# A change to a kernel

A Trainium2 kernel in Tile for eight cores. Each change is traced through the code before it is run; then its result is given, and at the end why.

## The inputs

From the reference program:

~~~python
kernel_name = 'mk_hybrid_d1_jaxref_r8_86414c'
~~~

The reference program's inputs, by name, type and shape, before any split over the cores:

~~~text
L0_attn_a_x: bfloat16 [4, 1024, 256]
L0_attn_a_q_w: bfloat16 [256, 256]
L0_attn_a_q_b: bfloat16 [256]
L0_attn_a_k_w: bfloat16 [256, 256]
L0_attn_a_k_b: bfloat16 [256]
L0_attn_a_v_w: bfloat16 [256, 256]
L0_attn_a_v_b: bfloat16 [256]
L0_attn_a_o_w: bfloat16 [256, 256]
L0_attn_a_o_b: bfloat16 [256]
L0_attn_b_Wq: bfloat16 [256, 256]
L0_attn_b_bq: bfloat16 [256]
L0_attn_b_Wk: bfloat16 [256, 256]
L0_attn_b_bk: bfloat16 [256]
L0_attn_b_Wv: bfloat16 [256, 256]
L0_attn_b_bv: bfloat16 [256]
L0_attn_b_Wo: bfloat16 [256, 256]
L0_attn_b_bo: bfloat16 [256]
L0_ffn_sw1: bfloat16 [2, 256, 176]
L0_ffn_sb1: bfloat16 [2, 176]
L0_ffn_sw2: bfloat16 [2, 176, 256]
L0_ffn_sb2: bfloat16 [2, 256]
L0_ffn_rw1: bfloat16 [32, 256, 176]
L0_ffn_rb1: bfloat16 [32, 176]
L0_ffn_rw2: bfloat16 [32, 176, 256]
L0_ffn_rb2: bfloat16 [32, 256]
L0_ffn_router_w: bfloat16 [256, 32]
L0_ffn_router_b: bfloat16 [32]
~~~

## The kernel

This version passes the check below.

~~~python
import numpy as np
import ml_dtypes
import concourse.bass as bass
import concourse.tile as tile
from concourse import mybir
BF = mybir.dt.bfloat16
F32 = mybir.dt.float32
AF = mybir.ActivationFunctionType
OP = mybir.AluOpType
AX = mybir.AxisListType
NT = 44
GROUPS = ((0,), (1,), (2,), (3,))
ORDER = tuple((L, g) for L in range(2) for g in range(len(GROUPS)))
NEG = -1.0e30
BIG = 3.0e38
def input_shard_spec():
    return {"L0_attn_a_x": (("core_a", "core_b"), None, None)}
class Slots:
    def __init__(self):
        self.t = 0
        self.work = {}
        self.ready = {}
        self.busy_m = False
        self.f_until = 0
        self.p_until = 0
        self.pool_until = 0
    def at(self, dt, ph, fn):
        self.work.setdefault(self.t + dt, {}).setdefault(ph, []).append(fn)
    def mark(self, key, dt):
        self.ready[key] = self.t + dt
    def ok(self, key):
        return self.ready.get(key, 1 << 30) <= self.t
    def drive(self, procs, until=1 << 30):
        idle = 0
        while (procs or self.work) and self.t < until:
            for p in list(procs):
                try:
                    next(p)
                except StopIteration:
                    procs.remove(p)
            cur = self.work.get(self.t, {})
            idle = 0 if cur else idle + 1
            assert idle < 100, "no progress"
            for ph in range(8):
                for fn in cur.get(ph, ()):
                    fn()
            self.work.pop(self.t, None)
            self.t += 1
def _consts():
    bf = ml_dtypes.bfloat16
    loc = np.arange(512)
    half, r = loc // 64, loc % 64
    kk = np.arange(128)
    maskb = np.where(kk[None, :] <= kk[:, None], 0.0, NEG).astype(np.float32)
    feac = np.zeros((2, 16, 4, 2, 128), np.float32)
    fear = np.zeros((2, 16, 512), np.float32)
    for c in range(2):
        own = 128 * half + 64 * c + r
        par = 128 * half + 64 * (1 - c) + r
        lim_own = half
        lim_par = half + (1 if c == 0 else 0)
        for s, (key, lim) in enumerate(((own, lim_own), (par, lim_par))):
            k4 = key.reshape(4, 128)
            feac[c, 0, :, s, :] = (k4 // 256) * 256
            feac[c, 1, :, s, :] = k4 % 256
            for i in range(1, 9):
                feac[c, 1 + i, :, s, :] = lim.reshape(4, 128) == i
        fear[c, 0] = -((own // 256) * 256)
        fear[c, 1] = -(own % 256)
        for i in range(1, 9):
            fear[c, 1 + i] = np.where(half < i, NEG, 0.0)
    fsel = np.zeros((16, 2, 2, 128), np.float32)
    for hh in range(4):
        for f in range(10):
            for L in range(2):
                if f >= 2:
                    fsel[f, L, :, 32 * hh + 19 + f] = 1.0
                elif L == 0:
                    fsel[f, L, 0, 32 * hh + 16 + f] = 1.0
                    fsel[f, L, 1, 32 * hh + 18 + f] = 1.0
    cst = np.zeros((128, 4), np.float32)
    for hh in range(4):
        cst[32 * hh + 18 : 32 * hh + 21, 0] = 1.0
        cst[32 * hh + 16 : 32 * hh + 18, 1] = 1.0
        cst[32 * hh + 20, 2] = 1.0
    ident = np.eye(128, dtype=np.float32)
    bsel = np.zeros((128, 2, 128), np.float32)
    for p in range(128):
        bsel[p, p // 64, 32 * ((p % 64) // 16) + p % 16] = 1.0
    sel = np.zeros((128, 128), np.float32)
    for p in range(128):
        sel[p // 4, p] = 1.0
    return dict(
        maskqk=maskb.astype(bf),
        maskkq=np.ascontiguousarray(maskb.T).astype(bf),
        feac=feac.reshape(2, 16, 1024).astype(bf),
        fear=fear.astype(bf),
        fsel=fsel.reshape(16, 512).astype(bf),
        cst=cst,
        ident=ident.astype(bf),
        sel=sel.astype(bf),
        bsel=bsel.reshape(128, 256).astype(bf),
    )
def kernel(tc, ins, outs):
    nc = tc.nc
    out = outs[0]
    K = _consts()
    dr = {k: nc.inline_tensor(v, name="cst_" + k) for k, v in K.items()}
    pid_sp = nc.sync.partition_id()
    c_sp = pid_sp % 2
    pid_v = nc.vector.partition_id()
    from contextlib import ExitStack
    with ExitStack() as st:
        W = st.enter_context(tc.sbuf_pool(name="w", bufs=1))
        P = st.enter_context(tc.sbuf_pool(name="p", bufs=1))
        WK = st.enter_context(tc.sbuf_pool(name="wk", bufs=2))
        HP = st.enter_context(tc.sbuf_pool(name="hp", bufs=8))
        PS = st.enter_context(tc.psum_pool(name="ps", bufs=2))
        PM = st.enter_context(tc.psum_pool(name="pm", bufs=2))
        PE2 = st.enter_context(tc.psum_pool(name="pe2", bufs=2))
        PY = st.enter_context(tc.psum_pool(name="py", bufs=1))
        PO = st.enter_context(tc.psum_pool(name="po", bufs=1))
        def ps(shape, dt=F32):
            return PS.tile(shape, dt, name="s", tag="s")
        xv = ins["L0_attn_a_x"][0].rearrange("(m h s r) d -> s h r m d", m=4, h=2, s=2, r=64)
        NG = range(len(GROUPS))
        n_of = [len(ms) for ms in GROUPS]
        xa = [P.tile([128, 4, 256], BF, name=f"xa{s}") for s in range(2)]
        xb = [[xa[s][:, GROUPS[g][0] : GROUPS[g][0] + n_of[g], :] for s in range(2)] for g in NG]
        def xload(m0, m1):
            for s in range(2):
                idx = c_sp if s == 0 else 1 - c_sp
                if m1 - m0 == 1:
                    nc.sync.dma_start(out=xa[s][:, m0, :], in_=xv[bass.ds(idx, 1), :, :, m0, :][0])
                    continue
                for h in range(2):
                    nc.sync.dma_start(
                        out=xa[s][64 * h : 64 * h + 64, m0:m1, :],
                        in_=xv[bass.ds(idx, 1), h, :, m0:m1, :][0],
                    )
        def const(name, shape, dt, dyn=False, eng=None):
            t = W.tile(shape, dt, name="k_" + name)
            src = dr[name][bass.ds(c_sp, 1), :, :][0] if dyn else dr[name][:, :]
            (eng or nc.sync).dma_start(out=t[:], in_=src)
            return t
        I = lambda n: ins["L0_" + n]
        def wload(name, eng, perm=False):
            t = W.tile([128, 2, 256], BF, name="raw_" + name)
            pat = "(p k) c -> p k c" if perm else "(k p) c -> p k c"
            eng.dma_start(out=t[:], in_=I(name)[:, :].rearrange(pat, p=128))
            return t
        def bcast_load(ap, n, name):
            t = W.tile([128, n], BF, name=name)
            nc.sync.dma_start(out=t[:], in_=ap.unsqueeze(0).broadcast_to([128, n]))
            return t
        pads = {}
        for n in ("WCa", "WRa", "WCb", "WRb"):
            pads[n] = W.tile([128, 2, 4, 4, 32], BF, name=n)
        feac = W.tile([128, 1024], BF, name="feac")
        fear = W.tile([128, 512], BF, name="fear")
        fsel = W.tile([128, 512], BF, name="fsel")
        for t in (fsel, feac, fear):
            nc.vector.memset(t[:], 0.0)
        raw = {}
        warm = W.tile([128, 4], F32, name="warm")
        xload(0, 1)
        ident = const("ident", [128, 128], BF, eng=nc.scalar)
        for n in ("attn_a_q_w", "attn_a_k_w", "attn_a_v_w"):
            raw[n] = wload(n, nc.scalar)
        cst = const("cst", [128, 4], F32)
        bsel = const("bsel", [128, 256], BF)
        bb = W.tile([128, 4, 2], BF, name="bb")
        for i, n in enumerate(("attn_a_q_b", "attn_a_k_b", "attn_b_bk", "attn_b_bq")):
            nc.sync.dma_start(out=bb[:, i, :], in_=I(n)[:].rearrange("(k p) -> p k", p=128))
        nc.sync.dma_start(out=fsel[0:16, :], in_=dr["fsel"][:, :])
        nc.sync.dma_start(out=feac[0:16, :], in_=dr["feac"][bass.ds(c_sp, 1), :, :][0])
        nc.sync.dma_start(out=fear[0:16, :], in_=dr["fear"][bass.ds(c_sp, 1), :, :][0])
        nhalf = W.tile([128, 4], F32, name="nhalf")
        nc.gpsimd.memset(nhalf[:], -0.5)
        for n in ("WCa", "WRa"):
            nc.gpsimd.memset(pads[n][:], 0.0)
        nc.vector.memset(warm[:], 0.0)
        nc.scalar.activation(warm[:], warm[:], AF.Exp)
        maskqk = const("maskqk", [128, 128], BF)
        xload(1, 4)
        biasp = W.tile([128, 4, 4], F32, name="biasp")
        def mkbias():
            bp = ps([128, 2, 4, 2])
            for gg in range(2):
                nc.tensor.matmul(
                    bp[:, gg], bsel[:, 128 * gg : 128 * gg + 128], bb[:].rearrange("p i k -> p (i k)"),
                    start=(gg == 0), stop=True, skip_group_check=True,
                )
            bo = biasp[:].rearrange("p i (k gg) -> p gg i k", gg=2)
            for i, (sc, col) in enumerate(((0.25, 0), (1.0, 1), (0.25, 2), (1.0, 3))):
                nc.vector.tensor_scalar(
                    out=bo[:, :, i], in0=bp[:, :, i], scalar1=sc, scalar2=cst[:, col : col + 1], op0=OP.mult, op1=OP.add
                )
        maskkq = const("maskkq", [128, 128], BF)
        raw["attn_a_o_w"] = wload("attn_a_o_w", nc.sync)
        rw = W.tile([128, 2, 32], BF, name="rw")
        nc.sync.dma_start(out=rw[:], in_=I("ffn_router_w")[:, :].rearrange("(p k) c -> p k c", p=128))
        sel = const("sel", [128, 128], BF)
        vbc = W.tile([128, 2, 2], BF, name="vbc")
        for i, n in enumerate(("attn_a_v_b", "attn_b_bv")):
            nc.sync.dma_start(out=vbc[:, i, :], in_=I(n)[:].rearrange("(k p) -> p k", p=128))
        obb = [bcast_load(I("attn_a_o_b")[:], 256, "oba"), bcast_load(I("attn_b_bo")[:], 256, "obb")]
        W1 = W.tile([128, 2, 32, 176], BF, name="W1")
        W1f = W1[:].rearrange("p k e h -> p k (e h)")
        def W1R(t):
            return 128, lambda k: W1f[:, k, t : t + 44 * 127 + 1 : 44]
        W1s = W.tile([128, 2, 2, 176], BF, name="W1s")
        W2 = W.tile([128, NT, 256], BF, name="W2")
        W2s = W.tile([128, 3, 256], BF, name="W2s")
        B2 = W.tile([34, 256], BF, name="B2")
        nc.sync.dma_start(out=W1s[:], in_=I("ffn_sw1")[:, :, :].rearrange("e (p k) h -> p e k h", p=128))
        nc.sync.dma_start(out=W2s[:, 0:2, :], in_=I("ffn_sw2")[:, 0:128, :].rearrange("e p d -> p e d"))
        for e in range(2):
            nc.sync.dma_start(out=W2s[48 * e : 48 * e + 48, 2, :], in_=I("ffn_sw2")[e, 128:176, :])
        w0s = W.tile([128, 2, 176], BF, name="w0s")
        w0r = W.tile([128, 32], BF, name="w0r")
        w0 = W.tile([128, 32, 176], BF, name="w0")
        nc.sync.dma_start(out=w0s[:], in_=I("ffn_sw1")[:, 0, :].unsqueeze(0).broadcast_to([128, 2, 176]))
        nc.sync.dma_start(out=w0r[:], in_=I("ffn_router_w")[0, :].unsqueeze(0).broadcast_to([128, 32]))
        nc.sync.dma_start(out=B2[0:32, :], in_=I("ffn_rb2")[:, :])
        nc.sync.dma_start(out=B2[32:34, :], in_=I("ffn_sb2")[:, :])
        W1r = W.tile([128, 32, 2, 176], BF, name="W1r")
        for q in range(4):
            nc.sync.dma_start(
                out=W1r[:, 8 * q : 8 * q + 8, :, :].rearrange("p e k h -> p e (k h)"),
                in_=I("ffn_rw1")[8 * q : 8 * q + 8, :, :].rearrange("e (p k) h -> p e (k h)", p=128),
            )
            nc.sync.dma_start(
                out=w0[:, 8 * q : 8 * q + 8, :],
                in_=I("ffn_rw1")[8 * q : 8 * q + 8, 0, :].unsqueeze(0).broadcast_to([128, 8, 176]),
            )
        w2v = I("ffn_rw2")[:, :, :].rearrange("e h d -> (e h) d").rearrange("(p t) d -> p t d", t=NT)
        for tq in range(4):
            nc.sync.dma_start(out=W2[:, 11 * tq : 11 * tq + 11, :], in_=w2v[:, 11 * tq : 11 * tq + 11, :])
        for n in ("attn_b_Wq", "attn_b_Wk", "attn_b_Wv"):
            raw[n] = wload(n, nc.sync, perm=True)
        raw["attn_b_Wo"] = wload("attn_b_Wo", nc.sync)
        def transpose_w(n, perm=True):
            tps = ps([128, 2, 256], BF)
            for k in range(2):
                for o in range(2):
                    src = raw[n][:, o, k::2] if perm else raw[n][:, o, 128 * k : 128 * k + 128]
                    nc.tensor.transpose(tps[:, k, 128 * o : 128 * o + 128], src, ident[:])
            return tps
        def padded(src, scale, name, eng):
            t = pads[name]
            if name[2] == "b":
                nc.gpsimd.memset(t[:], 0.0)
            if eng is nc.scalar:
                for k in range(2):
                    nc.scalar.activation(
                        t[:, k, :, :, 0:16].rearrange("p g h d -> p (g h) d"),
                        src[:, k, :].rearrange("p (c d) -> p c d", d=16), AF.Copy, scale=scale,
                    )
                return t
            for k in range(2):
                (eng or nc.vector).tensor_scalar(
                    out=t[:, k, :, :, 0:16].rearrange("p g h d -> p (g h) d"),
                    in0=src[:, k, :].rearrange("p (c d) -> p c d", d=16),
                    scalar1=scale, scalar2=None, op0=OP.mult,
                )
            return t
        def plain(src, name):
            t = W.tile([128, 2, 256], BF, name=name)
            nc.scalar.copy(t[:], src[:])
            return t
        WC, WR, WV, WO = [None, None], [None, None], [None, None], [None, None]
        eps = 1e-5
        S = Slots()
        def ln_a(tiles):
            n = len(tiles)
            mv = WK.tile([128, n, 2], F32, name=f"mv{n}", bufs=3)
            for i, t in enumerate(tiles):
                bs = WK.tile([128, 6], F32, name="bs")
                nc.vector.bn_stats(out=bs[:], in_=t)
                nc.vector.bn_aggr(out=mv[:, i, :], in_=bs[:])
            rs = WK.tile([128, n], F32, name=f"rs{n}", bufs=3)
            nc.gpsimd.tensor_scalar(out=rs[:], in0=mv[:, :, 1], scalar1=eps, scalar2=0.0, op0=OP.add, op1=OP.add)
            nc.gpsimd.tensor_tensor(out=rs[:], in0=rs[:], in1=nhalf[:, 0:n], op=OP.pow)
            return mv, rs
        def ln_b(tiles, mvrs, one=False):
            mv, rs = mvrs
            xns = []
            for i, t in enumerate(tiles):
                xn = WK.tile([128, 256], BF, name="xn", bufs=6)
                nc.vector.tensor_scalar(
                    out=xn[:], in0=t, scalar1=mv[:, i, 0:1], scalar2=rs[:, i : i + 1],
                    op0=OP.subtract, op1=OP.mult,
                )
                if one:
                    nc.vector.memset(xn[:, 0:1], 1.0)
                xns.append(xn)
            return xns
        def ln_stats(tiles, one=False):
            return ln_b(tiles, ln_a(tiles), one)
        def fill(cnt):
            if S.f_until >= S.t + 5:
                return
            t = ps([128, 512])
            for _ in range(cnt):
                nc.tensor.matmul(t[:], ident[:], feac[:, 0:512], start=True, stop=True, skip_group_check=True)
        def ln_turn(xns, dst, copy=None):
            for i, xn in enumerate(xns):
                tp = ps([128, 2, 128], BF)
                for k in range(2):
                    nc.tensor.transpose(tp[:, k, :], xn[:, k::2], ident[:])
                (copy or nc.vector.tensor_copy)(dst[:, :, 128 * i : 128 * i + 128], tp[:])
        def ln_slots(tiles, dst, d, one=False):
            box = []
            S.at(0, 5, lambda: box.extend(ln_stats(tiles, one)))
            S.at(d, 5, lambda: ln_turn(box, dst))
        RT = [P.tile([128, 4, 4, 128], BF, name=f"RT{L}") for L in range(2)]
        CT = [P.tile([128, 4, 4, 2, 128], BF, name=f"CT{L}") for L in range(2)]
        V = [P.tile([128, 4, 2, 16, 17], BF, name=f"V{L}") for L in range(2)]
        NM = [P.tile([128, 4, 32], BF, name=f"NM{i}") for i in range(4)]
        nmi = [0]
        def proj_qd(L, g, qd, xO, xP):
            m0, n = GROUPS[g][0], n_of[g]
            crp = ps([128, 384])
            cpf = crp[:, 0:256]
            cp = cpf.rearrange("p (m s k) -> p m s k", m=n, s=2)
            rp = crp[:, 256:384]
            for k in range(2):
                for s, xs in enumerate((xO, xP)):
                    nc.tensor.matmul(
                        cp[:, :, s, :], WC[L][:, k, qd, :, :].rearrange("p h d -> p (h d)"), xs[:, k, :],
                        start=(k == 0 and s == 0), stop=(k == 1), skip_group_check=True,
                    )
            nc.tensor.matmul(
                cpf, fsel[:, 256 * L : 256 * L + 128], feac[:, 256 * m0 : 256 * (m0 + n)],
                start=False, stop=True, skip_group_check=True,
            )
            for k in range(2):
                nc.tensor.matmul(
                    rp, WR[L][:, k, qd, :, :].rearrange("p h d -> p (h d)"), xO[:, k, :],
                    start=False, stop=False, skip_group_check=True,
                )
            nc.tensor.matmul(
                rp, fsel[:, 256 * L + 128 : 256 * L + 256], fear[:, 128 * m0 : 128 * (m0 + n)], start=False, stop=True,
                skip_group_check=True,
            )
            nc.scalar.activation(
                CT[L][:, qd, m0 : m0 + n].rearrange("p m s k -> p (m s k)"), cpf,
                AF.Identity, bias=biasp[:, 2 * L, qd : qd + 1],
            )
            nc.scalar.activation(
                RT[L][:, qd, m0 : m0 + n, :].rearrange("p m q -> p (m q)"), rp,
                AF.Identity, bias=biasp[:, 2 * L + 1, qd : qd + 1],
            )
        def proj_v(L, g, i, xO, xP):
            m = GROUPS[g][i]
            vp = ps([128, 2, 256])
            for s, xs in enumerate((xO, xP)):
                for k in range(2):
                    nc.tensor.matmul(
                        vp[:, s, :], xs[:, k, 128 * i : 128 * i + 128], WV[L][:, k, :],
                        start=(s == 0 and k == 0), stop=(k == 1), skip_group_check=True,
                    )
            nc.scalar.copy(
                V[L][:, m, :, :, 0:16].rearrange("p s h d -> p (s h) d"),
                vp[:].rearrange("p s (h d) -> p (s h) d", d=16),
            )
        def project(L, g, xO, xP):
            for qd in range(4):
                S.at(0, 5, lambda qd=qd: proj_qd(L, g, qd, xO, xP))
                S.mark(("proj", L, g, qd), 1)
                S.p_until = S.t + 2
                yield
                if qd == 0:
                    for i in range(n_of[g]):
                        S.at(0, 5, lambda i=i: proj_v(L, g, i, xO, xP))
                        S.mark(("v", L, g), 1)
                        yield
        RM = {}
        mcount, ecount = [0], [0]
        def mbank():
            mcount[0] += 1
            if S.t >= S.f_until and mcount[0] % 3 == 0:
                return PY.tile([128, 512], F32, name="y", tag="y")
            return PM.tile([128, 512], F32, name="m", tag="m")
        def ebank():
            ecount[0] += 1
            if S.t >= S.f_until and S.t >= S.p_until and ecount[0] % 3 == 0:
                return ps([128, 512])
            return PE2.tile([128, 512], F32, name="e", tag="e")
        def max_pair(L, g, qd, m, ch, pair, box):
            nch = 1 if m < 2 else 2
            ncols = min(256 * (m + 1) - 512 * ch, 512)
            hs = (2 * pair, 2 * pair + 1)
            tiles = {}
            def mms():
                for hh in hs:
                    tiles[hh] = mbank()
                    nc.tensor.matmul(
                        tiles[hh][:, 0:ncols],
                        RT[L][32 * hh : 32 * hh + 32, qd, m, :],
                        CT[L][32 * hh : 32 * hh + 32, qd, 2 * ch : 2 * ch + ncols // 256].rearrange("p m s k -> p (m s k)"),
                        start=True, stop=True, skip_group_check=True,
                    )
            def red():
                if "mx" not in box:
                    box["mx"] = WK.tile([128, 4, nch], F32, name=f"mx{nch}", bufs=4)
                for hh in hs:
                    if ch == nch - 1:
                        nc.tensor.matmul(
                            tiles[hh][:, ncols - 256 : ncols - 128], ident[:], maskqk[:],
                            start=False, stop=True, skip_group_check=True,
                        )
                for hh in hs:
                    nc.vector.tensor_reduce(
                        out=box["mx"][:, hh, ch : ch + 1], in_=tiles[hh][:, 0:ncols], axis=AX.X, op=OP.max
                    )
            S.at(0, 0, mms)
            S.at(0, 1, red)
        def max_done(L, g, qd, i, box):
            m = GROUPS[g][i]
            def neg():
                nm = NM[nmi[0] % 4]
                nmi[0] += 1
                box["nm"] = nm
                mx = box["mx"]
                if m < 2:
                    nc.vector.tensor_scalar(
                        out=nm[:, :, 20], in0=mx[:, :, 0], scalar1=-1.0, scalar2=None, op0=OP.mult
                    )
                else:
                    nc.vector.tensor_reduce(out=nm[:, :, 20], in_=mx[:], axis=AX.X, op=OP.max, negate=True)
            def turn():
                if i == 0:
                    RM[L, g, qd] = WK.tile([128, 256], BF, name="rm", bufs=4)
                tp = ps([128, 128], BF)
                nc.tensor.transpose(tp[:], box["nm"][:].rearrange("p h d -> p (h d)"), ident[:])
                nc.vector.tensor_tensor(
                    out=RM[L, g, qd][:, 128 * i : 128 * i + 128], in0=RT[L][:, qd, m, :], in1=tp[:], op=OP.add
                )
            S.at(0, 1, neg)
            S.at(1, 5, turn)
        def proc_max():
            for L, g in ORDER:
                for qd in range(4):
                    while not S.ok(("proj", L, g, qd)):
                        S.busy_m = False
                        yield
                    S.busy_m = True
                    for i, m in enumerate(GROUPS[g]):
                        box = {}
                        nch = 1 if m < 2 else 2
                        for ch in range(nch):
                            for j in range(2):
                                max_pair(L, g, qd, m, ch, S.t % 2, box)
                                if ch == nch - 1 and j == 1:
                                    max_done(L, g, qd, i, box)
                                    if i == n_of[g] - 1:
                                        S.mark(("rm", L, g, qd), 2)
                                yield
            S.busy_m = False
        def exp_units(g):
            ms = GROUPS[g]
            units, cur, used = [], [], 0
            for km in range(ms[-1] + 1):
                i0 = next(i for i, m in enumerate(ms) if m >= km)
                nq = 128 * (len(ms) - i0)
                if used + 2 * nq > 512:
                    units.append(cur)
                    cur, used = [], 0
                cur.append((km, i0, nq, used))
                used += 2 * nq
            units.append(cur)
            return units
        def exp_pair(L, g, qd, unit, pair, ob):
            ms = GROUPS[g]
            hs = (2 * pair, 2 * pair + 1)
            total = unit[-1][3] + 2 * unit[-1][2]
            tiles, pts = {}, {}
            def mms():
                for hh in hs:
                    tiles[hh] = ebank()
                st = True
                for km, i0, nq, c0 in unit:
                    for s in range(2):
                        for hh in hs:
                            nc.tensor.matmul(
                                tiles[hh][:, c0 + s * nq : c0 + (s + 1) * nq],
                                CT[L][32 * hh : 32 * hh + 32, qd, km, s, :],
                                RM[L, g, qd][32 * hh : 32 * hh + 32, 128 * i0 : 128 * i0 + nq],
                                start=st, stop=True, skip_group_check=True,
                            )
                        st = False
            def ex():
                for km, i0, nq, c0 in unit:
                    if km in ms:
                        for hh in hs:
                            nc.tensor.matmul(
                                tiles[hh][:, c0 : c0 + 128], ident[:], maskkq[:], start=False, stop=True,
                                skip_group_check=True,
                            )
                for hh in hs:
                    pts[hh] = WK.tile([128, 512], BF, name=f"P{hh}", tag=f"P{hh}", bufs=3)
                    nc.scalar.activation(pts[hh][:, 0:total], tiles[hh][:, 0:total], AF.Exp)
            def pv():
                if not ob:
                    ob.append(PO.tile([128, 512], F32, name="o", tag="o"))
                    ob.append(True)
                for hh in hs:
                    h = 4 * qd + hh
                    for km, i0, nq, c0 in unit:
                        for i in range(i0, len(ms)):
                            for s in range(2):
                                c = c0 + s * nq + 128 * (i - i0)
                                nc.tensor.matmul(
                                    ob[0][:, 68 * i + 17 * hh : 68 * i + 17 * hh + 17], pts[hh][:, c : c + 128], V[L][:, km, s, h, :],
                                    start=ob[1], stop=True, skip_group_check=True,
                                )
                                ob[1] = False
            S.at(0, 0, mms)
            S.at(0, 1, ex)
            S.at(1, 3, pv)
        def norm(qd, ob, on, n):
            oq = ob[0][:, 0 : 68 * n].rearrange("p (i h d) -> p i h d", i=n, h=4)
            rec = WK.tile([128, n, 4, 1], F32, name=f"rec{n}")
            nc.vector.reciprocal(rec[:], oq[:, :, :, 16:17])
            nc.vector.tensor_tensor(
                out=on[:, :, 4 * qd : 4 * qd + 4, :], in0=oq[:, :, :, 0:16],
                in1=rec[:].broadcast_to([128, n, 4, 16]), op=OP.mult,
            )
        def out_turn(on, oTs, n):
            for i in range(n):
                tp = ps([128, 2, 128], BF)
                for k in range(2):
                    nc.tensor.transpose(
                        tp[:, k, :], on[:, i, 8 * k : 8 * k + 8, :].rearrange("p h d -> p (h d)"), ident[:]
                    )
                oT = WK.tile([128, 2, 128], BF, name="oT", bufs=4)
                nc.scalar.copy(oT[:], tp[:])
                oTs.append(oT)
        def out_proj(L, g, oTs):
            for i in range(n_of[g]):
                yp = ps([128, 256])
                for k in range(2):
                    nc.tensor.matmul(yp[:], oTs[i][:, k, :], WO[L][:, k, :], start=(k == 0), stop=(k == 1))
                nc.vector.tensor_tensor(out=X[g][:, i, :], in0=X[g][:, i, :], in1=yp[:], op=OP.add)
        def proc_exp():
            for L, g in ORDER:
                n = n_of[g]
                on = WK.tile([128, n, 16, 16], BF, name=f"on{n}")
                units = exp_units(g)
                for qd in range(4):
                    while not (S.ok(("rm", L, g, qd)) and S.ok(("v", L, g))):
                        yield
                    ob = []
                    for u in units:
                        for j in range(2):
                            exp_pair(L, g, qd, u, 1 - S.t % 2, ob)
                            if u is units[-1] and j == 1:
                                S.at(1, 3, lambda qd=qd, ob=ob, on=on, n=n: norm(qd, ob, on, n))
                                if qd == 3:
                                    oTs = []
                                    S.at(2, 1, lambda on=on, oTs=oTs, n=n: out_turn(on, oTs, n))
                                    S.at(2, 5, lambda L=L, g=g, oTs=oTs: out_proj(L, g, oTs))
                                    S.mark(("x", L, g), 2)
                            yield
        G = [P.tile([128, n_of[g], 34], BF, name=f"G{g}") for g in NG]
        def router(g, xT):
            n = n_of[g]
            lp = ps([128, n, 32])
            for i in range(n):
                for k in range(2):
                    nc.tensor.matmul(
                        lp[:, i, :], xT[:, k, 128 * i : 128 * i + 128], rw[:, k, :],
                        start=(i == 0 and k == 0), stop=(k == 1), skip_group_check=True,
                    )
            lg = WK.tile([128, n, 32], F32, name=f"lg{n}")
            nc.vector.tensor_copy(lg[:], lp[:])
            m8 = WK.tile([128, n, 8], F32, name=f"m8{n}")
            nmx = WK.tile([128, n], F32, name=f"nmx{n}")
            ex = WK.tile([128, n, 32], F32, name=f"ex{n}")
            sm = WK.tile([128, n], F32, name=f"sm{n}")
            for i in range(n):
                nc.vector.max(out=m8[:, i, :], in_=lg[:, i, :])
            nc.vector.tensor_scalar(out=nmx[:], in0=m8[:, :, 0], scalar1=-1.0, scalar2=None, op0=OP.mult)
            for i in range(n):
                nc.scalar.activation(ex[:, i, :], lg[:, i, :], AF.Exp, bias=nmx[:, i : i + 1])
                nc.vector.scalar_tensor_tensor(
                    out=ex[:, i, :], in0=lg[:, i, :], scalar=m8[:, i, 5:6], in1=ex[:, i, :],
                    op0=OP.is_ge, op1=OP.mult, accum_out=sm[:, i : i + 1],
                )
            nc.vector.reciprocal(sm[:], sm[:])
            for i in range(n):
                nc.vector.tensor_scalar(
                    out=G[g][:, i, 0:32], in0=ex[:, i, :], scalar1=sm[:, i : i + 1], scalar2=None, op0=OP.mult
                )
        GT, GB = {}, {}
        def gates(L, g):
            n = n_of[g]
            gp = ps([34, 128 * n], BF)
            for i in range(n):
                nc.tensor.transpose(gp[:, 128 * i : 128 * i + 128], G[g][:, i, :], ident[:])
            GT[L, g] = WK.tile([34, 128 * n], BF, name=f"gT{n}")
            nc.vector.tensor_copy(GT[L, g][:], gp[:])
        def gates2(L, g):
            n = n_of[g]
            gbp = ps([128, 128 * n])
            nc.tensor.matmul(gbp[:], sel[0:34, :], GT[L, g][:], start=True, stop=True)
            GB[L, g] = WK.tile([128, 128 * n], BF, name=f"gb{n}")
            nc.vector.tensor_copy(GB[L, g][:], gbp[:])
        def w1s(t):
            if t < 2:
                return 128, lambda k: W1s[:, t, k, 0:128]
            return 96, lambda k: W1x[:, k, :]
        def w2s(t):
            return (W2s[:, t, :], 128) if t < 2 else (W2s[0:96, 2, :], 96)
        def ffn(L, g, xT, xres, dst):
            fb = {}
            n = n_of[g]
            nq = 128 * n
            per = 4 // n
            jobs = [(lo, min(lo + per, 3), True) for lo in range(0, 3, per)]
            jobs += [(lo, lo + per, False) for lo in range(0, NT, per)]
            def yacc(i, lhsT, rhs):
                if "y" not in fb:
                    fb["y"] = PY.tile([128, n, 256], F32, name="y", tag="y")
                    fb["st"] = True
                nc.tensor.matmul(fb["y"][:, i, :], lhsT, rhs, start=fb["st"], stop=True, skip_group_check=True)
                fb["st"] = False
            def first(lo, hi, shared, hsb):
                hp = ps([128, per, nq])
                hs = HP.tile([128, per, nq], BF, name="hs", tag="hs")
                hsb.append(hs)
                w1f = w1s if shared else W1R
                for i, t in enumerate(range(lo, hi)):
                    kk, aps = w1f(t)
                    for k in range(2):
                        nc.tensor.matmul(
                            hp[0:kk, i, :], aps(k), xT[:, k, :],
                            start=(i == 0 and k == 0), stop=(k == 1), skip_group_check=True,
                        )
                if not shared:
                    nc.scalar.activation(hs[:], hp[:], AF.Relu)
                else:
                    full = min(hi, 2) - lo
                    if full > 0:
                        nc.scalar.activation(hs[:, 0:full, :], hp[:, 0:full, :], AF.Relu, scale=0.5)
                    if hi == 3:
                        nc.scalar.activation(hs[0:96, 2 - lo, :], hp[0:96, 2 - lo, :], AF.Relu, scale=0.5)
            def gate(hsb, eng):
                eng.tensor_tensor(
                    out=hsb[0][:], in0=hsb[0][:],
                    in1=GB[L, g][:].unsqueeze(1).broadcast_to([128, per, nq]), op=OP.mult,
                )
            def second(lo, hi, shared, hsb):
                for i, t in enumerate(range(lo, hi)):
                    w2, kk = w2s(t) if shared else (W2[:, t, :], 128)
                    for q in range(n):
                        yacc(q, hsb[0][0:kk, i, 128 * q : 128 * q + 128], w2)
            def bias2():
                for q in range(n):
                    yacc(q, GT[L, g][:, 128 * q : 128 * q + 128], B2[:, :])
            gslot = S.ready["gb", L, g]
            for j, (lo, hi, shared) in enumerate(jobs):
                hsb = []
                S.f_until = S.t + 5
                a = (lo, hi, shared, hsb)
                S.at(0, 2, lambda a=a: first(*a))
                if not shared:
                    eng = nc.vector if S.t < S.pool_until or (not S.busy_m and j % 3) else nc.gpsimd
                    S.at(max(0, gslot - S.t), 2, lambda hsb=hsb, eng=eng: gate(hsb, eng))
                    S.at(max(3, gslot + 2 - S.t), 4, lambda a=a: second(*a))
                else:
                    S.at(2, 4, lambda a=a: second(*a))
                if j == 4:
                    S.at(max(1, gslot - S.t), 4, bias2)
                if j == len(jobs) - 1:
                    def fin():
                        for q in range(n):
                            nc.vector.tensor_tensor(
                                out=dst[:, q, :], in0=xres[:, q, :], in1=fb["y"][:, q, :], op=OP.add
                            )
                    S.at(3, 4, fin)
                yield
        base = [None, None]
        def mkbase(L):
            if L == 0:
                WO[0] = plain(transpose_w("attn_a_o_w", perm=False), "WOa")
            else:
                WV[1], WO[1] = raw["attn_b_Wv"], raw["attn_b_Wo"]
            bp = ps([128, 256])
            for k in range(2):
                nc.tensor.matmul(
                    bp[:], vbc[:, L, k : k + 1].broadcast_to([128, 128]), WO[L][:, k, :], start=(k == 0), stop=(k == 1)
                )
            b_ = W.tile([128, 256], F32, name=f"base{L}")
            nc.vector.tensor_tensor(out=b_[:], in0=bp[:], in1=obb[L][:], op=OP.add)
            base[L] = b_
        X = [P.tile([128, n_of[g], 256], F32, name=f"X{g}") for g in NG]
        xO = [P.tile([128, 2, 128 * n_of[g]], BF, name=f"xO{g}") for g in NG]
        xP = [P.tile([128, 2, 128 * n_of[g]], BF, name=f"xP{g}") for g in NG]
        xF = [P.tile([128, 2, 128 * n_of[g]], BF, name=f"xF{g}") for g in NG]
        W1x = W.tile([128, 2, 96], BF, name="W1x")
        def late():
            for k in range(2):
                nc.gpsimd.tensor_tensor(out=rw[:, k, :], in0=rw[:, k, :], in1=w0r[:], op=OP.subtract)
                nc.gpsimd.tensor_tensor(out=W1s[:, :, k, :], in0=W1s[:, :, k, :], in1=w0s[:], op=OP.subtract)
            for e in range(2):
                nc.gpsimd.tensor_copy(W1x[:, :, 48 * e : 48 * e + 48], W1s[:, e, :, 128:176])
                nc.sync.dma_start(out=W1x[0:1, 0, 48 * e : 48 * e + 48], in_=I("ffn_sb1")[e, 128:176].unsqueeze(0))
            nc.sync.dma_start(out=rw[0:1, 0, :], in_=I("ffn_router_b")[:].unsqueeze(0))
            nc.sync.dma_start(out=W1s[0:1, :, 0, :], in_=I("ffn_sb1")[:, :].unsqueeze(0))
        def fold(q, k, eng):
            eng.tensor_tensor(
                out=W1[:, k, 4 * q : 4 * q + 4, :], in0=W1r[:, 4 * q : 4 * q + 4, k, :],
                in1=w0[:, 4 * q : 4 * q + 4, :], op=OP.subtract,
            )
            if k == 0:
                nc.sync.dma_start(
                    out=W1[0:1, 0, 4 * q : 4 * q + 4, :], in_=I("ffn_rb1")[4 * q : 4 * q + 4, :].unsqueeze(0)
                )
        def addbase(L, g):
            for mm in range(n_of[g]):
                nc.gpsimd.tensor_tensor(
                    out=X[g][:, mm, :], in0=(xb[g][0] if L == 0 else X[g])[:, mm, :], in1=base[L][:], op=OP.add
                )
        def exchange(g):
            with tc.collective(replica_groups=[list(range(8))], shared_outs=[ev[g][:]], sems=1) as cc:
                (recv,) = cc.sems
                cc.remote_dma_broadcast_einops(
                    ev[g][:], xO[g][:].rearrange("p k c -> p (k c)"), remote_sem=recv, repeat="R p f -> S p R f"
                )
                cc.wait_inc(recv, 16, acquire=[ev[g][:]])
            evq = ev[g][:].rearrange("p (b s) f -> p b s f", s=2)
            nc.vector.tensor_copy(
                xP[g][:].rearrange("p k c -> p (k c)"),
                evq[:, bass.ds(pid_v // 2, 1), bass.ds(1 - pid_v % 2, 1), :].rearrange("p a b f -> p (a b f)"),
            )
        ov = out[:, :, :].rearrange("b (m h c r) d -> b c h r m d", m=4, h=2, c=2, r=64)
        def output(g, yo):
            with tc.collective(replica_groups=[list(range(8))], shared_outs=[ev[g][:]], sems=1) as cc:
                (recv,) = cc.sems
                cc.remote_dma_broadcast_einops(
                    ev[g][:], yo[:].rearrange("p m c -> p (m c)"), remote_sem=recv, repeat="R p f -> S p R f"
                )
                cc.wait_inc(recv, 16, acquire=[ev[g][:]])
            for h in range(2):
                for c in range(2):
                    for i, m in enumerate(GROUPS[g]):
                        (nc.sync if c == 0 else nc.scalar).dma_start(
                            out=ov[:, c, h, :, m, :].rearrange("b r d -> r b d"),
                            in_=ev[g][64 * h : 64 * h + 64, c::2, 256 * i : 256 * i + 256],
                        )
        ev = [P.tile([128, 8, 256 * n_of[g]], BF, name=f"ev{g}") for g in NG]
        yo = [P.tile([128, n_of[g], 256], BF, name=f"yo{g}") for g in NG]
        def setup0():
            WC[0] = padded(transpose_w("attn_a_q_w"), 0.25, "WCa", None)
            WR[0] = padded(transpose_w("attn_a_k_w"), 1.0, "WRa", nc.scalar)
        def setup1():
            WV[0] = plain(transpose_w("attn_a_v_w"), "WVa")
        def padb():
            WC[1] = padded(raw["attn_b_Wk"], 0.25, "WCb", nc.gpsimd)
            WR[1] = padded(raw["attn_b_Wq"], 1.0, "WRb", nc.gpsimd)
        def xtiles(g):
            return [X[g][:, i, :] for i in range(n_of[g])]
        LNB = {}
        def proc_proj():
            def src(g, s):
                return [xb[g][s][:, i, :] for i in range(n_of[g])]
            def pre(g, stage):
                for s in range(2):
                    if stage == 0:
                        LNB[g, s] = ln_a(src(g, s))
                    elif stage == 1:
                        LNB[g, s] = ln_b(src(g, s), LNB[g, s])
                    else:
                        ln_turn(LNB[g, s], (xO, xP)[s][g], nc.scalar.copy if g == 0 and s else None)
            def begin():
                pre(0, 0)
                nc.gpsimd.memset(V[0][:, :, :, :, 16:17], 1.0)
                for t in NM:
                    nc.gpsimd.memset(t[:], 0.0)
                for t in G:
                    nc.gpsimd.memset(t[:, :, 32:34], 0.5)
                nc.gpsimd.memset(V[1][:, :, :, :, 16:17], 1.0)
                pre(0, 1)
                setup0()
                pre(0, 2)
                mkbias()
                setup1()
            S.at(0, 5, begin)
            for g in NG[1:]:
                for stage in range(3):
                    S.at((0, 2, 4, 6)[g] + stage, 5, lambda g=g, stage=stage: pre(g, stage))
            yield
            S.at(6, 5, lambda: mkbase(0))
            S.at(7, 6, lambda: [addbase(0, i) for i in NG])
            S.at(8, 6, late)
            pq = [(q, 0) for q in range(8)] + [(q, 1) for q in range(2)]
            for i, (q, k) in enumerate(pq):
                S.at(4 + i, 7, lambda q=q, k=k: fold(q, k, nc.gpsimd))
            for q in range(2, 8):
                S.at(8 + q, 7, lambda q=q: fold(q, 1, nc.vector))
            S.at(17, 7, padb)
            for g in NG:
                yield from project(0, g, xO[g], xP[g])
            S.at(0, 5, lambda: mkbase(1))
            yield
            for g in NG:
                while not S.ok(("xo", g)):
                    yield
                yield from project(1, g, xO[g], xP[g])
        def proc_ln():
            for L, g in ORDER:
                while not S.ok(("x", L, g)):
                    yield
                box = []
                S.at(0, 6, lambda g=g, box=box: box.append(ln_a(xtiles(g))))
                S.at(1, 1, lambda g=g, box=box: box.append(ln_b(xtiles(g), box[0], True)))
                S.at(1, 5, lambda g=g, box=box: (fill(6), ln_turn(box[1], xF[g])))
                S.at(2, 0, lambda: fill(2))
                S.at(2, 1, lambda g=g: router(g, xF[g]))
                S.at(3, 5, lambda L=L, g=g: gates(L, g))
                S.at(4, 1, lambda L=L, g=g: gates2(L, g))
                S.mark(("xf", L, g), 2)
                S.mark(("gb", L, g), 4)
        def proc_ffn():
            for L, g in ORDER:
                while not S.ok(("xf", L, g)):
                    yield
                yield from ffn(L, g, xF[g], X[g], X[g] if L == 0 else yo[g])
                if L == 0:
                    box = []
                    S.at(3, 5, lambda g=g, box=box: box.append(ln_a(xtiles(g))))
                    S.at(4, 1, lambda g=g, box=box: box.append(ln_b(xtiles(g), box[0])))
                    S.at(4, 5, lambda g=g, box=box: ln_turn(box[1], xO[g]))
                    S.at(4, 6, lambda g=g: exchange(g))
                    S.at(6, 6, lambda g=g: addbase(1, g))
                    S.mark(("xo", g), 9)
                    S.pool_until = S.t + 8
                else:
                    S.at(2, 6, lambda g=g: output(g, yo[g]))
        procs = [proc_max(), proc_exp(), proc_ln(), proc_ffn(), proc_proj()]
        with tc.manual_schedule(engines={mybir.EngineType.PE, mybir.EngineType.DVE, mybir.EngineType.Pool}):
            S.drive(procs, until=18)
        with tc.manual_schedule(engines={mybir.EngineType.PE}):
            S.drive(procs)
~~~

## The check

Each version is built for the chip and then run in the instruction-level simulator with its race detector on. The run must end, and the outputs must be finite and agree with the reference within bounds. A version can fail by a data race, a semaphore race, a deadlock, NaN or inf, wrong values, a read of memory that it has not written, or a refusal by the build. The simulator fills memory that was never written with NaN and refuses most reads of bytes that still belong to an earlier tile. Tile gives a tile its slot at its first write; tiles of one tag take their slots in the order in which the code first writes them, while other ready work may be reordered; a deadlock over slots is found when the kernel is built.

## Change 1, to the kernel above

~~~diff
--- before.py
+++ after.py
@@ -235,11 +235,12 @@
                 in_=I("ffn_rw1")[8 * q : 8 * q + 8, 0, :].unsqueeze(0).broadcast_to([128, 8, 176]),
             )
         w2v = I("ffn_rw2")[:, :, :].rearrange("e h d -> (e h) d").rearrange("(p t) d -> p t d", t=NT)
-        for tq in range(4):
-            nc.sync.dma_start(out=W2[:, 11 * tq : 11 * tq + 11, :], in_=w2v[:, 11 * tq : 11 * tq + 11, :])
-        for n in ("attn_b_Wq", "attn_b_Wk", "attn_b_Wv"):
-            raw[n] = wload(n, nc.sync, perm=True)
-        raw["attn_b_Wo"] = wload("attn_b_Wo", nc.sync)
+        def load2():
+            for tq in range(4):
+                nc.sync.dma_start(out=W2[:, 11 * tq : 11 * tq + 11, :], in_=w2v[:, 11 * tq : 11 * tq + 11, :])
+            for n in ("attn_b_Wq", "attn_b_Wk", "attn_b_Wv"):
+                raw[n] = wload(n, nc.sync, perm=True)
+            raw["attn_b_Wo"] = wload("attn_b_Wo", nc.sync)
         def transpose_w(n, perm=True):
             tps = ps([128, 2, 256], BF)
             for k in range(2):
@@ -417,6 +418,31 @@
                     )
             S.at(0, 0, mms)
             S.at(0, 1, red)
+        def max_quad(L, g, qd, box):
+            banks = []
+            def mms():
+                banks.extend((mbank(), mbank()))
+                for hh in range(4):
+                    c = 256 * (hh // 2)
+                    nc.tensor.matmul(
+                        banks[hh % 2][:, c : c + 256],
+                        RT[L][32 * hh : 32 * hh + 32, qd, 0, :],
+                        CT[L][32 * hh : 32 * hh + 32, qd, 0].rearrange("p s k -> p (s k)"),
+                        start=(hh < 2), stop=True, skip_group_check=True,
+                    )
+            def red():
+                box["mx"] = WK.tile([128, 4, 1], F32, name="mx1", bufs=4)
+                for hh in range(4):
+                    c = 256 * (hh // 2)
+                    nc.tensor.matmul(
+                        banks[hh % 2][:, c : c + 128], ident[:], maskqk[:], start=False, stop=True, skip_group_check=True
+                    )
+                for b in range(2):
+                    nc.vector.tensor_reduce(
+                        out=box["mx"][:, b::2, 0], in_=banks[b][:].rearrange("p (j c) -> p j c", j=2), axis=AX.X, op=OP.max
+                    )
+            S.at(0, 0, mms)
+            S.at(0, 1, red)
         def max_done(L, g, qd, i, box):
             m = GROUPS[g][i]
             def neg():
@@ -450,6 +476,12 @@
                     for i, m in enumerate(GROUPS[g]):
                         box = {}
                         nch = 1 if m < 2 else 2
+                        if m == 0:
+                            max_quad(L, g, qd, box)
+                            max_done(L, g, qd, i, box)
+                            S.mark(("rm", L, g, qd), 2)
+                            yield
+                            continue
                         for ch in range(nch):
                             for j in range(2):
                                 max_pair(L, g, qd, m, ch, S.t % 2, box)
@@ -520,6 +552,41 @@
             S.at(0, 0, mms)
             S.at(0, 1, ex)
             S.at(1, 3, pv)
+        def exp_quad(L, g, qd, ob):
+            banks, pts = [], []
+            def mms():
+                banks.extend((ebank(), ebank()))
+                for s in range(2):
+                    for hh in range(4):
+                        c = 256 * (hh // 2) + 128 * s
+                        nc.tensor.matmul(
+                            banks[hh % 2][:, c : c + 128],
+                            CT[L][32 * hh : 32 * hh + 32, qd, 0, s, :],
+                            RM[L, g, qd][32 * hh : 32 * hh + 32, 0:128],
+                            start=(s == 0 and hh < 2), stop=True, skip_group_check=True,
+                        )
+            def ex():
+                for hh in range(4):
+                    c = 256 * (hh // 2)
+                    nc.tensor.matmul(
+                        banks[hh % 2][:, c : c + 128], ident[:], maskkq[:], start=False, stop=True, skip_group_check=True
+                    )
+                for b in range(2):
+                    pt = WK.tile([128, 512], BF, name=f"P{b}", tag=f"P{b}", bufs=3)
+                    nc.scalar.activation(pt[:], banks[b][:], AF.Exp)
+                    pts.append(pt)
+            def pv():
+                ob.append(PO.tile([128, 512], F32, name="o", tag="o"))
+                for hh in range(4):
+                    for s in range(2):
+                        c = 256 * (hh // 2) + 128 * s
+                        nc.tensor.matmul(
+                            ob[0][:, 17 * hh : 17 * hh + 17], pts[hh % 2][:, c : c + 128], V[L][:, 0, s, 4 * qd + hh, :],
+                            start=(hh == 0 and s == 0), stop=True, skip_group_check=True,
+                        )
+            S.at(0, 0, mms)
+            S.at(0, 1, ex)
+            S.at(1, 3, pv)
         def norm(qd, ob, on, n):
             oq = ob[0][:, 0 : 68 * n].rearrange("p (i h d) -> p i h d", i=n, h=4)
             rec = WK.tile([128, n, 4, 1], F32, name=f"rec{n}")
@@ -554,8 +621,12 @@
                         yield
                     ob = []
                     for u in units:
-                        for j in range(2):
-                            exp_pair(L, g, qd, u, 1 - S.t % 2, ob)
+                        quad = GROUPS[g][-1] == 0
+                        for j in (1,) if quad else range(2):
+                            if quad:
+                                exp_quad(L, g, qd, ob)
+                            else:
+                                exp_pair(L, g, qd, u, 1 - S.t % 2, ob)
                             if u is units[-1] and j == 1:
                                 S.at(1, 3, lambda qd=qd, ob=ob, on=on, n=n: norm(qd, ob, on, n))
                                 if qd == 3:
@@ -796,11 +867,10 @@
             S.at(6, 5, lambda: mkbase(0))
             S.at(7, 6, lambda: [addbase(0, i) for i in NG])
             S.at(8, 6, late)
-            pq = [(q, 0) for q in range(8)] + [(q, 1) for q in range(2)]
-            for i, (q, k) in enumerate(pq):
-                S.at(4 + i, 7, lambda q=q, k=k: fold(q, k, nc.gpsimd))
-            for q in range(2, 8):
-                S.at(8 + q, 7, lambda q=q: fold(q, 1, nc.vector))
+            for q in range(8):
+                S.at(4 + q, 7, lambda q=q: fold(q, 0, nc.gpsimd))
+                S.at(6 + q, 7, lambda q=q: fold(q, 1, nc.vector))
+            S.at(9, 7, load2)
             S.at(17, 7, padb)
             for g in NG:
                 yield from project(0, g, xO[g], xP[g])
@@ -817,7 +887,7 @@
                 box = []
                 S.at(0, 6, lambda g=g, box=box: box.append(ln_a(xtiles(g))))
                 S.at(1, 1, lambda g=g, box=box: box.append(ln_b(xtiles(g), box[0], True)))
-                S.at(1, 5, lambda g=g, box=box: (fill(6), ln_turn(box[1], xF[g])))
+                S.at(1, 5, lambda L=L, g=g, box=box: (fill(6 if L + g else 2), ln_turn(box[1], xF[g])))
                 S.at(2, 0, lambda: fill(2))
                 S.at(2, 1, lambda g=g: router(g, xF[g]))
                 S.at(3, 5, lambda L=L, g=g: gates(L, g))
~~~

### Trace

1. The hunks in order.
- `load2` wraps the W2 and `attn_b_*` DMAs and defers them.
- `max_quad` puts four heads into two `mbank()` banks and writes `mx1`.
- `proc_max` uses it for m == 0, one slot per qd.
- `exp_quad` uses two `ebank()` banks, tags `P0`/`P1`, and one `o` bank.
- `proc_exp` uses it for group 0 with only `j = 1`.
- The folds are rescheduled: k=0 at 4+q on Pool, k=1 at 6+q on Vector. `load2` goes at 9.
- `fill(6 if L + g else 2)` shortens one filler.

2. `load2`. The second resumption of `proc_proj` runs at t=1, so `S.at(9, 7, load2)` lands at (10, phase 7) and `padb` at (18, 7). `padb` reads `raw["attn_b_Wk"]` and `raw["attn_b_Wq"]` under names that `load2` has set. `mkbase(1)` comes after all of `project(0, ...)`: four groups of five slots starting at t=1, hence t=21. The names exist before each use. W2's first reader is found in step 6.

3. `max_quad` values. `banks[0]` holds hh 0 in columns 0..255 and hh 2 in 256..511; `banks[1]` holds hh 1 and 3. `start=(hh < 2)` clears a bank's bits and writes the low half. hh 2 and 3 then find clear bits in the high half and overwrite. The mask matmul adds at `c : c + 128`, the own-key half, as `ncols - 256 : ncols - 128` did. `box["mx"][:, b::2, 0]` receives [128, 2], the heads b and b+2, which matches j. Every column is written before the reduce. The arithmetic closes.

4. `max_quad` row tiles. hh 0 reads partitions 0..31 and hh 2 reads 64..95, both K=32, so they sit in row groups 0 and 2. Both write `banks[0]` on all 128 partitions. Can they run together? On PSUM, the Trainium skill says that different row tiles may not access one bank at the same time, that software must keep them apart, and that a collision raises an error or gives wrong sums. Completion in program order does not prevent the overlap. The instruction between them, hh 1, is another row tile and holds nothing back. `max_pair` gave each hh its own bank. `exp_quad` repeats the pattern with `banks[hh % 2]`. This is a real bank conflict on the chip. Whether the simulator's race detector follows row tiles inside TensorE is not shown by the printed lines. It stays open as a possible B.

5. `exp_quad` values. For s=0 the four heads fill columns 0..127 and 256..383; for s=1 they fill 128..255 and 384..511. Only hh 0 and 1 at s=0 clear bits. The mask lands on s=0 columns. `pts[hh % 2][:, c : c + 128]` picks the right head and side. In `ob`, one start precedes writes to columns 0..67, and `norm` reads `0 : 68`. `norm` was queued at the same (t+1, 3) after `pv`, because `exp_quad` is called first, so the list order holds. `ob` gets a single element, and `norm` reads only `ob[0]`. Tags `P0` and `P1` keep shape [128, 512]. This closes.

6. New slot times for L=0, g=0. `project` queues qd 0 at t=1 (ready 2), v at t=2 (ready 3), and qd 1, 2, 3 at t=3, 4, 5 (ready 4, 5, 6).
- `proc_max` runs its quads at t=2, 4, 5, 6, so `("rm", ...)` is ready at 4, 6, 7, 8.
- `proc_exp` runs at t=4, 6, 7, 8. At t=8, `S.mark(("x", L, g), 2)` gives 10, and `out_proj` is at (10, 5).
- `proc_ln` at t=10 marks xf at 12 and gb at 14.
- `proc_ffn` starts at t=12. With n=1 and per=4, job 0 is the shared (0, 3), and job 1, `(0, 4, False)`, is issued at t=13.
- Job 1's `first` runs at (13, 2). Its `second` runs at max(3, 14+2-13) = 3, hence (16, 4), after W2's loads were issued at (10, 7).

W2 therefore closes, since Tile orders the read after the DMA.

7. What does `first` at (13, 2) read? `W1R(0)` is `W1f[:, k, 0 : 5589 : 44]`: 128 columns spread over all 5632. Column 44p belongs to expert p // 4, so each routed matmul reads all 32 experts, for both k.

Who has written them? `fold(q, 0)` runs at t = 1+4+q, that is 5 to 12, phase 7, so k=0 is complete at (12, 7). `fold(q, 1)` runs at t = 1+6+q, that is 7 to 14, phase 7. q=6 (experts 24..27) is emitted at (13, 7) and q=7 (experts 28..31) at (14, 7). Both follow the matmul at (13, 2). The next job at (14, 2) also precedes q=7.

8. Could something else write those bytes first? W1 is written only in `fold`, apart from its one-row DMA for k == 0. No memset covers W1. Could the scheduler move the fold ahead? Tile takes dependencies from the order of the trace: a read traced before the write makes the write wait for the read. PE, DVE and Pool are under `manual_schedule` until t=18, and both slots fall inside it. The reversal is therefore fixed.

9. Cross-check on the passing timing. Two slots per qd gave max pairs at t=2..9, rm of the last qd at 11, exp at 11 and 12, x at 14, xf at 16, and the first routed job at (17, 2). The last fold there was 1+8+7 = 16, phase 7, one slot ahead. The change brings the reader forward by four slots and the last fold by only two. The count agrees with the old code and fails with the new one.

10. Other early readers. `late` at (9, 6) finishes rw and W1s before `router` at (12, 1) and job 0 at (12, 2). `addbase(0)` at (8, 6) precedes `out_proj` at (10, 5). `mkbase(0)` at (7, 5) sets WO before that. These close. The changed `fill` writes a scratch PSUM tile that nobody reads, which is harmless.

11. Weighing. The read of `W1[:, 1, 24:32, :]` at (13, 2) before its only writers at (13, 7) and (14, 7) follows on every schedule. Those bytes were never written and hold the simulator's NaN fill. It can surface as the unwritten read itself. The row-tile sharing of a bank in both quads is earlier in time, but depends on the detector modelling overlap within TensorE. The forecast is a failure by a read of memory never written, with the bank conflict as the main alternative.

Verdict before the run: it reads memory that it has not written, or goes out of bounds (chance of passing: 4 in 100).

### Result

The version failed with a data race.

~~~text
concourse.bass_interp.WorkerRaceCondition: Worker process crashed during simulation: 1 (exit code 1), 2 (exit code 1), 3 (exit code 1), 4 (exit code 1), 5 (exit code 1), 6 (exit code 1), 7 (exit code 1), 8 (exit code 1)
Worker 1 raised bass_rust.PsumBankConflict: PSUM bank conflict (core 0): PE WRITE(m_330) and the earlier PE WRITE(m_330) both use PSUM bank 2, partitions 0-31, and nothing orders them: the earlier instruction is PE instruction #54 and engine PE is only synchronized with PE instructions through #52. PSUM collision: two Tensor Engine matmuls from different row tiles (stationary operands at SBUF partitions 0 and 64, tiling mode 32x128) write the same PSUM bank quadrant (partitions 0-127 and 0-127) without ordering. The PE array runs different row tiles of one tiling mode concurrently; on trn2 thi [cut]
Prior Instruction I-332 :  PE Matmult out=[dt.float32@m_330_set:[[512, 128], [1, 256]]] in=[dt.bfloat16@CT0_215_set:[[4096, 32], [1, 256]], dt.bfloat16@RT0_213_set:[[2048, 32], [1, 128]]] start_tensor_calc=True stop_tensor_calc=True tile_size=(32, 128) tile_position=(0, 0) ldweights=False  layer=timed_kernel
Current Instruction I-334 :  PE Matmult out=[dt.float32@m_330_set+256:[[512, 128], [1, 256]]] in=[dt.bfloat16@CT0_215_set+262144:[[4096, 32], [1, 256]], dt.bfloat16@RT0_213_set+131072:[[2048, 32], [1, 128]]] start_tensor_calc=False stop_tensor_calc=True tile_size=(32, 128) tile_position=(64, 0) ldweights=False  layer=timed_kernel
Prior Instruction Traceback:
File "kernel.py", line 915, in kernel
S.drive(procs, until=18)
File "kernel.py", line 46, in drive
fn()
File "kernel.py", line 427, in mms
nc.tensor.matmul(
~~~

## Trying a fix

Step 4 found it: I-332 and I-334 are `max_quad`'s hh 0 and 2, stationary partitions 0 and 64, both in `banks[0]`; `exp_quad` shares it. A full-array matmul must separate the pairs; the moved masks supply it. Step 7's late W1 folds are mended too.

~~~diff
--- before.py
+++ after.py
@@ -425,4 +425,9 @@
                 for hh in range(4):
                     c = 256 * (hh // 2)
+                    if hh == 2:
+                        for b in range(2):
+                            nc.tensor.matmul(
+                                banks[b][:, 0:128], ident[:], maskqk[:], start=False, stop=True, skip_group_check=True
+                            )
                     nc.tensor.matmul(
                         banks[hh % 2][:, c : c + 256],
@@ -433,5 +438,5 @@
             def red():
                 box["mx"] = WK.tile([128, 4, 1], F32, name="mx1", bufs=4)
-                for hh in range(4):
+                for hh in range(2, 4):
                     c = 256 * (hh // 2)
                     nc.tensor.matmul(
@@ -557,6 +562,11 @@
             def mms():
                 banks.extend((ebank(), ebank()))
-                for s in range(2):
-                    for hh in range(4):
+                for hh in range(4):
+                    if hh == 2:
+                        for b in range(2):
+                            nc.tensor.matmul(
+                                banks[b][:, 0:128], ident[:], maskkq[:], start=False, stop=True, skip_group_check=True
+                            )
+                    for s in range(2):
                         c = 256 * (hh // 2) + 128 * s
                         nc.tensor.matmul(
@@ -567,5 +577,5 @@
                         )
             def ex():
-                for hh in range(4):
+                for hh in range(2, 4):
                     c = 256 * (hh // 2)
                     nc.tensor.matmul(
@@ -870,5 +880,5 @@
             for q in range(8):
                 S.at(4 + q, 7, lambda q=q: fold(q, 0, nc.gpsimd))
-                S.at(6 + q, 7, lambda q=q: fold(q, 1, nc.vector))
+                S.at(min(6 + q, 11), 7, lambda q=q: fold(q, 1, nc.vector))
             S.at(9, 7, load2)
             S.at(17, 7, padb)
~~~

Masks with 128-partition operands now stand between heads 0, 1 and 2, 3 in both quads; the passing pairs already follow row tiles with such masks in one bank. Each half still gets one mask, and start flags are unchanged. The k=1 folds end at (12, 7), before the routed read at (13, 2). The main risk is that the detector may not count a tiling-mode change as ordering; a later slot fault could also be hidden. Chance of passing: 82 in 100.

The patched version failed with a data race.

~~~text
concourse.bass_interp.WorkerRaceCondition: Worker process crashed during simulation: 1 (exit code 1), 2 (exit code 1), 3 (exit code 1), 4 (exit code 1), 5 (exit code 1), 6 (exit code 1), 7 (exit code 1), 8 (exit code 1)
Worker 1 raised bass_rust.PsumBankConflict: PSUM bank conflict (core 0): PE WRITE(m_330) and the earlier PE WRITE(m_330) both use PSUM bank 2, partitions 0-31, and nothing orders them: the earlier instruction is PE instruction #54 and engine PE is only synchronized with PE instructions through #52. PSUM collision: two Tensor Engine matmuls from different row tiles (stationary operands at SBUF partitions 0 and 64, tiling mode 32x128) write the same PSUM bank quadrant (partitions 0-127 and 0-127) without ordering. The PE array runs different row tiles of one tiling mode concurrently; on trn2 thi [cut]
[cut]
~~~

### A second try, on top of the first

The same message returns: `m_330`, PE instruction #54, partitions 0 and 64. The cause stands, but the first patch fell short. It put the two mask matmuls between hh 1 and hh 2, and the detector still has PE synchronized only through #52, so they do not order the row tiles. The W1 part was not reached. In `max_quad`, hh 0 and 2 still share `banks[0]`, and hh 1 and 3 share `banks[1]`; `exp_quad` does the same. A repair can give each head its own bank tile, whose slot passes on only after another engine has read it, as in `max_pair` and `exp_pair`. PSUM holds 8 banks and the pools take all of them, so four at once are not to be had. Two pairs follow within the one slot, the second allocating after the reduces or Exps of the first.

~~~diff
--- before.py
+++ after.py
@@ -422,29 +422,27 @@
             banks = []
             def mms():
-                banks.extend((mbank(), mbank()))
-                for hh in range(4):
-                    c = 256 * (hh // 2)
-                    if hh == 2:
-                        for b in range(2):
-                            nc.tensor.matmul(
-                                banks[b][:, 0:128], ident[:], maskqk[:], start=False, stop=True, skip_group_check=True
-                            )
+                pair_mms(0)
+            def pair_mms(j):
+                banks[:] = (mbank(), mbank())
+                for hh in (2 * j, 2 * j + 1):
                     nc.tensor.matmul(
-                        banks[hh % 2][:, c : c + 256],
+                        banks[hh % 2][:, 0:256],
                         RT[L][32 * hh : 32 * hh + 32, qd, 0, :],
                         CT[L][32 * hh : 32 * hh + 32, qd, 0].rearrange("p s k -> p (s k)"),
-                        start=(hh < 2), stop=True, skip_group_check=True,
+                        start=True, stop=True, skip_group_check=True,
                     )
             def red():
                 box["mx"] = WK.tile([128, 4, 1], F32, name="mx1", bufs=4)
-                for hh in range(2, 4):
-                    c = 256 * (hh // 2)
-                    nc.tensor.matmul(
-                        banks[hh % 2][:, c : c + 128], ident[:], maskqk[:], start=False, stop=True, skip_group_check=True
-                    )
-                for b in range(2):
-                    nc.vector.tensor_reduce(
-                        out=box["mx"][:, b::2, 0], in_=banks[b][:].rearrange("p (j c) -> p j c", j=2), axis=AX.X, op=OP.max
-                    )
+                for j in range(2):
+                    if j == 1:
+                        pair_mms(1)
+                    for b in range(2):
+                        nc.tensor.matmul(
+                            banks[b][:, 0:128], ident[:], maskqk[:], start=False, stop=True, skip_group_check=True
+                        )
+                    for b in range(2):
+                        nc.vector.tensor_reduce(
+                            out=box["mx"][:, 2 * j + b, 0:1], in_=banks[b][:, 0:256], axis=AX.X, op=OP.max
+                        )
             S.at(0, 0, mms)
             S.at(0, 1, red)
@@ -561,29 +559,27 @@
             banks, pts = [], []
             def mms():
-                banks.extend((ebank(), ebank()))
-                for hh in range(4):
-                    if hh == 2:
-                        for b in range(2):
-                            nc.tensor.matmul(
-                                banks[b][:, 0:128], ident[:], maskkq[:], start=False, stop=True, skip_group_check=True
-                            )
-                    for s in range(2):
-                        c = 256 * (hh // 2) + 128 * s
+                pair_mms(0)
+            def pair_mms(j):
+                banks[:] = (ebank(), ebank())
+                for s in range(2):
+                    for hh in (2 * j, 2 * j + 1):
                         nc.tensor.matmul(
-                            banks[hh % 2][:, c : c + 128],
+                            banks[hh % 2][:, 128 * s : 128 * s + 128],
                             CT[L][32 * hh : 32 * hh + 32, qd, 0, s, :],
                             RM[L, g, qd][32 * hh : 32 * hh + 32, 0:128],
-                            start=(s == 0 and hh < 2), stop=True, skip_group_check=True,
+                            start=(s == 0), stop=True, skip_group_check=True,
                         )
             def ex():
-                for hh in range(2, 4):
-                    c = 256 * (hh // 2)
-                    nc.tensor.matmul(
-                        banks[hh % 2][:, c : c + 128], ident[:], maskkq[:], start=False, stop=True, skip_group_check=True
-                    )
-                for b in range(2):
-                    pt = WK.tile([128, 512], BF, name=f"P{b}", tag=f"P{b}", bufs=3)
-                    nc.scalar.activation(pt[:], banks[b][:], AF.Exp)
-                    pts.append(pt)
+                for j in range(2):
+                    if j == 1:
+                        pair_mms(1)
+                    for b in range(2):
+                        nc.tensor.matmul(
+                            banks[b][:, 0:128], ident[:], maskkq[:], start=False, stop=True, skip_group_check=True
+                        )
+                    for b in range(2):
+                        if j == 0:
+                            pts.append(WK.tile([128, 512], BF, name=f"P{b}", tag=f"P{b}", bufs=3))
+                        nc.scalar.activation(pts[b][:, 256 * j : 256 * j + 256], banks[b][:, 0:256], AF.Exp)
             def pv():
                 ob.append(PO.tile([128, 512], F32, name="o", tag="o"))
~~~

Each bank tile now holds one row tile and its mask, and its reader finishes before the slot passes on, as in the passing pairs. At most two tiles per quad are live, so the slot count is that of `max_pair` and `exp_pair`. The probability layout that `pv` reads is unchanged. W1's folds stay complete by (12, 7). What remains is a wait cycle from allocations inside phase 1, or a fault of the shortened timing that was hidden so far. Chance of passing: 84 in 100.

The patched version passed the check.

The run confirms that a bank tile per head, read by Vector or Scalar before its slot passes on, satisfies the check; the patched version was not run on a chip. The patch cures the fault. It gives up two heads per bank, but keeps one slot per `qd`. The first try's "the moved masks supply it" is false. The second try's "At most two tiles per quad are live" is too strong: `mbank()` takes the `y` bank on some calls, so a tile of the second pair can be live before both tiles of the first have been read. The `min(6 + q, 11)` hunk was not tested alone.

## Why change 1 failed

The deciding rule is on the PSUM page of the Trainium skill: different row tiles may not access one bank at the same time, and software must keep them apart. Disjoint columns do not help. The first try adds that full-array matmuls between the pairs do not count as order for the detector.

Before the change, `max_pair` and `exp_pair` took a bank tile per head, and Vector or Scalar read it before its slot passed on.

A chip would be harmed: that page reports error 1004 for such writes at four or more fp32 columns, and `max_quad`'s have 256.

The trace in hindsight. Step 11 went wrong in its ranking. Step 4 had called the shared bank a real conflict, yet step 11 put it second, since it "depends on the detector modelling overlap within TensorE". That doubt set aside the rule that step 4 had cited, and the check counts races as failures.

The slots settled the order: the first `max_quad` runs its `mms` at (2, 0), and the W1 read comes at (13, 2). Even step 11 granted that the quads come earlier.

The second fault's arithmetic in step 7 recounts correctly, but no run showed that fault: both failing runs stopped at the bank conflict. The patched version keeps the early routed read and has its last k=1 folds at (12, 7), so its pass agrees with the count without proving that the fold hunk was needed.

To carry over. When heads are packed into fewer PSUM banks, list each matmul's stationary start partition beside its bank: writes from two different row tiles of one tiling mode into one bank and partition quadrant with nothing ordering them are a fault, whatever columns they use. A full-array matmul between them is not such an order for the detector; a read by another engine before the slot passes on is. Rank faults found by the slot at which each is met.
